# Expert routing: one-hot list building for the slot inversion split into four half-size parts over two alternating buffers

A Trainium2 kernel in raw Bass, reviewed for correctness before it was run.

## The reference

~~~python
import numpy as np
import jax
import jax.numpy as jnp
def _softmax(x, axis=-1):
    return jax.nn.softmax(x, axis=axis)
def _gelu(x):
    return jax.nn.gelu(x, approximate=True)
def _silu(x):
    return jax.nn.silu(x)
def _sigmoid(x):
    return jax.nn.sigmoid(x)
def _layernorm(x, axis=-1, eps=1e-05):
    m = jnp.mean(x, axis=axis, keepdims=True)
    v = jnp.var(x, axis=axis, keepdims=True)
    return (x - m) / jnp.sqrt(v + eps)
def _scatter_add(tgt, idx, src, axis=0):
    return tgt.at[idx].add(src)
def _segment_sum(src, seg, n):
    return jax.ops.segment_sum(src, seg, n)
kernel_name = 'mk_flamingo_gated_d2_seqx_r8_5b5477'
def setup_inputs(seed: int=0):
    np.random.seed(seed)
    _w = jnp.asarray
    def _rec_inputs():
        import jax
        import jax.numpy as jnp
        _rk = jax.random.key(seed)
        x = 7.22e-05 + 1 * jax.random.normal(jax.random.fold_in(_rk, 1), (32, 128, 128), jnp.float32)
        _lenS = 128 - jax.random.randint(jax.random.fold_in(_rk, 7), (32,), 0, max(1, 128 // 4) + 1, jnp.int32)
        _lenS2 = 128 - jax.random.randint(jax.random.fold_in(_rk, 8), (32,), 0, max(1, 128 // 4) + 1, jnp.int32)
        _ctx_1024P = jax.random.normal(jax.random.fold_in(_rk, 11), (32, 16, 128), jnp.float32)
        _ctx_1024c = jax.random.dirichlet(jax.random.fold_in(_rk, 511), 0.3 * jnp.ones((16,), jnp.float32), (32, 128))
        _ctx_1024t = jnp.einsum('bsk,bkd->bsd', _ctx_1024c, _ctx_1024P)
        _ctx_1024t = _ctx_1024t * jax.lax.rsqrt(jnp.mean(jnp.square(_ctx_1024t)) + 1e-12) * 0.953939
        ctx_1024 = 4.13588e-05 + 0.999923 * (_ctx_1024t + 0.3 * jax.random.normal(jax.random.fold_in(_rk, 611), (32, 128, 128), jnp.float32))
        _validS = jnp.arange(128)[None, :] < _lenS[:, None]
        _validS2 = jnp.arange(128)[None, :] < _lenS2[:, None]
        _causal = jnp.tril(jnp.ones((128, 128), dtype=bool))
        mask_Bx1xSxS2_ik1 = jnp.where(jnp.broadcast_to(_validS2[:, None, None, :], (32, 1, 128, 128)), 1, 0).astype(jnp.int32)
        _g = jax.random.normal(jax.random.fold_in(_rk, 9001), (2, 2), jnp.float32)
        _g = jnp.sign(_g) * jnp.maximum(jnp.abs(_g), 1.0) + (_g == 0) * 1.0
        g_xattn = _g[0]
        g_ffn = _g[1]
        return (x, ctx_1024, mask_Bx1xSxS2_ik1, g_xattn, g_ffn)
    x, ctx_1024, mask_Bx1xSxS2_ik1, g_xattn, g_ffn = _rec_inputs()
    def _L0_xattn_setup():
        import jax, jax.numpy as jnp
        import numpy as np
        D_MODEL = 128
        N_HEADS = 16
        D_K = D_MODEL // N_HEADS
        NEG = -1000000000.0
        key = jax.random.key(seed)
        k1, k2, k3, k4 = jax.random.split(key, 4)
        B, S = (4, 256)
        query = jax.random.normal(k1, (B, S, D_MODEL), dtype=jnp.float32)
        key_t = jax.random.normal(k2, (B, S, D_MODEL), dtype=jnp.float32)
        value = jax.random.normal(k3, (B, S, D_MODEL), dtype=jnp.float32)
        mask = jax.random.randint(k4, (B, 1, S, S), 0, 2, dtype=jnp.int32)
        return {'query': query, 'key': key_t, 'value': value, 'mask': mask}
    _L0_xattn_all = _L0_xattn_setup()
    _L0_xattn_in = {k: v for k, v in _L0_xattn_all.items() if k in ()}
    del _L0_xattn_all
    def _L0_ffn_setup():
        import jax, jax.numpy as jnp
        import numpy as np
        D_MODEL, D_FF, N_EXPERTS, TOP_K = (128, 512, 8, 2)
        key = jax.random.key(seed)
        k0, k1, k2, k3 = jax.random.split(key, 4)
        x = jax.random.normal(k0, (2, 256, D_MODEL), dtype=jnp.float32)
        Wg = jax.random.normal(k1, (D_MODEL, N_EXPERTS), dtype=jnp.float32) * 0.02
        W1 = jax.random.normal(k2, (N_EXPERTS, D_MODEL, D_FF), dtype=jnp.float32) * 0.02
        b1 = jnp.zeros((N_EXPERTS, D_FF), dtype=jnp.float32)
        W2 = jax.random.normal(k3, (N_EXPERTS, D_FF, D_MODEL), dtype=jnp.float32) * 0.02
        b2 = jnp.zeros((N_EXPERTS, D_MODEL), dtype=jnp.float32)
        return {'x': x, 'Wg': Wg, 'W1': W1, 'b1': b1, 'W2': W2, 'b2': b2}
    _L0_ffn_all = _L0_ffn_setup()
    _L0_ffn_in = {k: v for k, v in _L0_ffn_all.items() if k in ('Wg', 'W1', 'b1', 'W2', 'b2')}
    del _L0_ffn_all
    def _L1_xattn_setup():
        import jax, jax.numpy as jnp
        import numpy as np
        B, S, D, NH = (2, 256, 128, 8)
        DH = D // NH
        EPS = 1e-06
        LN_EPS = 1e-05
        def _mlstm_cell(q, k, v, igate_w, igate_b, fgate_w, fgate_b, ln_scale):
            Slen = q.shape[0]
            ifg = jnp.concatenate([q, k, v], axis=-1)
            ig = (ifg @ igate_w.T + igate_b).T
            fg = (ifg @ fgate_w.T + fgate_b).T
            qh = q.reshape(Slen, NH, DH).transpose(1, 0, 2)
            kh = k.reshape(Slen, NH, DH).transpose(1, 0, 2)
            vh = v.reshape(Slen, NH, DH).transpose(1, 0, 2)
            log_f = jax.nn.log_sigmoid(fg)
            cs = jnp.cumsum(log_f, axis=1)
            fg_mat = cs[:, :, None] - cs[:, None, :]
            mask = jnp.tril(jnp.ones((Slen, Slen), dtype=bool))
            log_fg_mat = jnp.where(mask, fg_mat, -jnp.inf)
            log_D = log_fg_mat + ig[:, None, :]
            max_log_D = jnp.max(log_D, axis=-1, keepdims=True)
            D_mat = jnp.exp(log_D - max_log_D)
            qk = jnp.einsum('hsd,htd->hst', qh, kh) / np.sqrt(DH)
            C = qk * D_mat
            normalizer = jnp.maximum(jnp.abs(C.sum(axis=-1, keepdims=True)), jnp.exp(-max_log_D))
            h = jnp.einsum('hst,htd->hsd', C / (normalizer + EPS), vh)
            h = h.transpose(1, 0, 2).reshape(Slen, D)
            mu = h.mean(axis=-1, keepdims=True)
            var = h.var(axis=-1, keepdims=True)
            return (h - mu) / jnp.sqrt(var + LN_EPS) * ln_scale
        key = jax.random.key(seed)
        ks = jax.random.split(key, 8)
        rnd = lambda k, sh, s=1.0: jax.random.normal(k, sh, dtype=jnp.float32) * s
        return {'q': rnd(ks[0], (B, S, D)), 'k': rnd(ks[1], (B, S, D)), 'v': rnd(ks[2], (B, S, D)), 'igate_w': rnd(ks[3], (NH, 3 * D), 0.02), 'igate_b': jnp.linspace(3.0, 6.0, NH, dtype=jnp.float32), 'fgate_w': rnd(ks[4], (NH, 3 * D), 0.02), 'fgate_b': rnd(ks[5], (NH,), 0.3162278), 'ln_scale': jnp.ones((D,), dtype=jnp.float32)}
    _L1_xattn_all = _L1_xattn_setup()
    _L1_xattn_in = {k: v for k, v in _L1_xattn_all.items() if k in ('igate_w', 'igate_b', 'fgate_w', 'fgate_b', 'ln_scale')}
    del _L1_xattn_all
    def _L1_ffn_setup():
        import jax, jax.numpy as jnp
        import numpy as np
        D_MODEL = 128
        D_HIDDEN = 512
        NUM_EXPERT = 8
        TOP_K = 2
        B, N = (1, 1024)
        def _expert_mlp(x, W1, b1, W2, b2, W3, b3):
            h = jax.nn.gelu(jnp.einsum('bnd,dh->bnh', x, W1) + b1, approximate=False)
            h = jax.nn.gelu(jnp.einsum('bnh,hk->bnk', h, W2) + b2, approximate=False)
            return jnp.einsum('bnh,hd->bnd', h, W3) + b3
        key = jax.random.key(seed)
        ks = jax.random.split(key, 8)
        s1 = 1.0 / np.sqrt(D_MODEL)
        s2 = 1.0 / np.sqrt(D_HIDDEN)
        return {'x': jax.random.normal(ks[0], (B, N, D_MODEL), jnp.float32), 'expert_tokens': jax.random.normal(ks[1], (NUM_EXPERT, D_MODEL), jnp.float32), 'W1': jax.random.normal(ks[2], (NUM_EXPERT, D_MODEL, D_HIDDEN), jnp.float32) * s1, 'b1': jnp.zeros((NUM_EXPERT, D_HIDDEN), jnp.float32), 'W2': jax.random.normal(ks[3], (NUM_EXPERT, D_HIDDEN, D_HIDDEN), jnp.float32) * s2, 'b2': jnp.zeros((NUM_EXPERT, D_HIDDEN), jnp.float32), 'W3': jax.random.normal(ks[4], (NUM_EXPERT, D_HIDDEN, D_MODEL), jnp.float32) * s2, 'b3': jnp.zeros((NUM_EXPERT, D_MODEL), jnp.float32)}
    _L1_ffn_all = _L1_ffn_setup()
    _L1_ffn_in = {k: v for k, v in _L1_ffn_all.items() if k in ('expert_tokens', 'W1', 'b1', 'W2', 'b2', 'W3', 'b3')}
    del _L1_ffn_all
    return {'x': x, 'ctx_1024': ctx_1024, 'mask_Bx1xSxS2_ik1': mask_Bx1xSxS2_ik1, 'g_xattn': g_xattn, 'g_ffn': g_ffn, 'L0_ffn_Wg': _L0_ffn_in['Wg'], 'L0_ffn_W1': _L0_ffn_in['W1'], 'L0_ffn_b1': _L0_ffn_in['b1'], 'L0_ffn_W2': _L0_ffn_in['W2'], 'L0_ffn_b2': _L0_ffn_in['b2'], 'L1_xattn_igate_w': _L1_xattn_in['igate_w'], 'L1_xattn_igate_b': _L1_xattn_in['igate_b'], 'L1_xattn_fgate_w': _L1_xattn_in['fgate_w'], 'L1_xattn_fgate_b': _L1_xattn_in['fgate_b'], 'L1_xattn_ln_scale': _L1_xattn_in['ln_scale'], 'L1_ffn_expert_tokens': _L1_ffn_in['expert_tokens'], 'L1_ffn_W1': _L1_ffn_in['W1'], 'L1_ffn_b1': _L1_ffn_in['b1'], 'L1_ffn_W2': _L1_ffn_in['W2'], 'L1_ffn_b2': _L1_ffn_in['b2'], 'L1_ffn_W3': _L1_ffn_in['W3'], 'L1_ffn_b3': _L1_ffn_in['b3']}
def reference(x, ctx_1024, mask_Bx1xSxS2_ik1, g_xattn, g_ffn, L0_ffn_Wg, L0_ffn_W1, L0_ffn_b1, L0_ffn_W2, L0_ffn_b2, L1_xattn_igate_w, L1_xattn_igate_b, L1_xattn_fgate_w, L1_xattn_fgate_b, L1_xattn_ln_scale, L1_ffn_expert_tokens, L1_ffn_W1, L1_ffn_b1, L1_ffn_W2, L1_ffn_b2, L1_ffn_W3, L1_ffn_b3):
    import jax
    import jax.numpy as jnp
    def _L0_xattn_ref(query, key, value, mask):
        import jax, jax.numpy as jnp
        import numpy as np
        D_MODEL = 128
        N_HEADS = 16
        D_K = D_MODEL // N_HEADS
        NEG = -1000000000.0
        B, S, _ = query.shape
        q = query.reshape(B, S, N_HEADS, D_K).transpose(0, 2, 1, 3)
        k = key.reshape(B, S, N_HEADS, D_K).transpose(0, 2, 1, 3)
        v = value.reshape(B, S, N_HEADS, D_K).transpose(0, 2, 1, 3)
        scale = jnp.asarray(np.sqrt(D_K), dtype=q.dtype)
        scores = jnp.einsum('bhqd,bhkd->bhqk', q, k) / scale
        scores = jnp.where(mask == 0, jnp.asarray(NEG, scores.dtype), scores)
        attn = jax.nn.softmax(scores, axis=-1)
        out = jnp.einsum('bhqk,bhkd->bhqd', attn, v)
        return out.transpose(0, 2, 1, 3).reshape(B, S, D_MODEL)
    def _L0_ffn_ref(x, Wg, W1, b1, W2, b2):
        import jax, jax.numpy as jnp
        import numpy as np
        D_MODEL, D_FF, N_EXPERTS, TOP_K = (128, 512, 8, 2)
        B = x.shape[:-1]
        xs = x.reshape(-1, x.shape[-1])
        T = xs.shape[0]
        gate_logits = xs @ Wg
        weights, sel = jax.lax.top_k(gate_logits, TOP_K)
        weights = jax.nn.softmax(weights.astype(jnp.float32), axis=1).astype(x.dtype)
        h = jax.nn.relu(jnp.einsum('td,edf->etf', xs, W1) + b1[:, None, :])
        out_e = jnp.einsum('etf,efd->etd', h, W2) + b2[:, None, :]
        tok = jnp.arange(T)
        picked = out_e[sel, tok[:, None]]
        out = jnp.einsum('tk,tkd->td', weights, picked)
        return out.reshape(*B, x.shape[-1])
    def _L1_xattn_ref(q, k, v, igate_w, igate_b, fgate_w, fgate_b, ln_scale):
        import jax, jax.numpy as jnp
        import numpy as np
        B, S, D, NH = (2, 256, 128, 8)
        DH = D // NH
        EPS = 1e-06
        LN_EPS = 1e-05
        def _mlstm_cell(q, k, v, igate_w, igate_b, fgate_w, fgate_b, ln_scale):
            Slen = q.shape[0]
            ifg = jnp.concatenate([q, k, v], axis=-1)
            ig = (ifg @ igate_w.T + igate_b).T
            fg = (ifg @ fgate_w.T + fgate_b).T
            qh = q.reshape(Slen, NH, DH).transpose(1, 0, 2)
            kh = k.reshape(Slen, NH, DH).transpose(1, 0, 2)
            vh = v.reshape(Slen, NH, DH).transpose(1, 0, 2)
            log_f = jax.nn.log_sigmoid(fg)
            cs = jnp.cumsum(log_f, axis=1)
            fg_mat = cs[:, :, None] - cs[:, None, :]
            mask = jnp.tril(jnp.ones((Slen, Slen), dtype=bool))
            log_fg_mat = jnp.where(mask, fg_mat, -jnp.inf)
            log_D = log_fg_mat + ig[:, None, :]
            max_log_D = jnp.max(log_D, axis=-1, keepdims=True)
            D_mat = jnp.exp(log_D - max_log_D)
            qk = jnp.einsum('hsd,htd->hst', qh, kh) / np.sqrt(DH)
            C = qk * D_mat
            normalizer = jnp.maximum(jnp.abs(C.sum(axis=-1, keepdims=True)), jnp.exp(-max_log_D))
            h = jnp.einsum('hst,htd->hsd', C / (normalizer + EPS), vh)
            h = h.transpose(1, 0, 2).reshape(Slen, D)
            mu = h.mean(axis=-1, keepdims=True)
            var = h.var(axis=-1, keepdims=True)
            return (h - mu) / jnp.sqrt(var + LN_EPS) * ln_scale
        return jax.vmap(lambda qq, kk, vv: _mlstm_cell(qq, kk, vv, igate_w, igate_b, fgate_w, fgate_b, ln_scale))(q, k, v)
    def _L1_ffn_ref(x, expert_tokens, W1, b1, W2, b2, W3, b3):
        import jax, jax.numpy as jnp
        import numpy as np
        D_MODEL = 128
        D_HIDDEN = 512
        NUM_EXPERT = 8
        TOP_K = 2
        B, N = (1, 1024)
        def _expert_mlp(x, W1, b1, W2, b2, W3, b3):
            h = jax.nn.gelu(jnp.einsum('bnd,dh->bnh', x, W1) + b1, approximate=False)
            h = jax.nn.gelu(jnp.einsum('bnh,hk->bnk', h, W2) + b2, approximate=False)
            return jnp.einsum('bnh,hd->bnd', h, W3) + b3
        scores = jnp.einsum('bnd,ed->bne', x, expert_tokens)
        _, topk_idx = jax.lax.top_k(scores, TOP_K)
        outputs = jnp.zeros_like(x)
        num_expert = W1.shape[0]
        for i in range(num_expert):
            w = jnp.mean((topk_idx == i).astype(x.dtype), axis=-1, keepdims=True)
            y = _expert_mlp(x, W1[i], b1[i], W2[i], b2[i], W3[i], b3[i])
            outputs = outputs + y * w
        return outputs
    x = x + jnp.tanh(g_xattn[0]) * _L0_xattn_ref(_layernorm(x, axis=-1), ctx_1024, ctx_1024, mask_Bx1xSxS2_ik1)
    x = x + jnp.tanh(g_ffn[0]) * _L0_ffn_ref(_layernorm(x, axis=-1), L0_ffn_Wg, L0_ffn_W1, L0_ffn_b1, L0_ffn_W2, L0_ffn_b2)
    x = x + jnp.tanh(g_xattn[1]) * _L1_xattn_ref(_layernorm(x, axis=-1), ctx_1024, ctx_1024, L1_xattn_igate_w, L1_xattn_igate_b, L1_xattn_fgate_w, L1_xattn_fgate_b, L1_xattn_ln_scale)
    x = x + jnp.tanh(g_ffn[1]) * _L1_ffn_ref(_layernorm(x, axis=-1), L1_ffn_expert_tokens, L1_ffn_W1, L1_ffn_b1, L1_ffn_W2, L1_ffn_b2, L1_ffn_W3, L1_ffn_b3)
    return x
_drawn_inputs = setup_inputs
def setup_inputs(seed=0):
    import zlib
    import numpy as np
    out = dict(_drawn_inputs(seed))
    spreads = {'g_ffn': (-1.0, 0.6),
     'L0_ffn_b1': (0.0, 0.1),
     'L0_ffn_b2': (0.0, 0.1),
     'L1_xattn_ln_scale': (1.0, 0.2),
     'L1_ffn_b1': (0.0, 0.417),
     'L1_ffn_b2': (0.0, 0.288),
     'L1_ffn_b3': (0.0, 0.1)}
    factors = {}
    for name, (base, spread) in spreads.items():
        noise = np.random.default_rng([zlib.crc32(name.encode()), seed]).standard_normal(out[name].shape)
        drawn = base * np.exp(spread * noise) if base else spread * noise
        out[name] = jnp.asarray(drawn.astype(out[name].dtype))
    for name, factor in factors.items():
        out[name] = (out[name] * factor).astype(out[name].dtype)
    return out
~~~

## The kernel before

This version passed the check below.

Parts that the change does not touch are left out, as marked.

~~~python
import concourse.bass as bass
from concourse import mybir
from contextlib import ExitStack
F32 = mybir.dt.float32
F32R = mybir.dt.float32r
BF16 = mybir.dt.bfloat16
I32 = mybir.dt.int32
U32 = mybir.dt.uint32
ALU = mybir.AluOpType
ACT = mybir.ActivationFunctionType
AX = mybir.AxisListType
P = 128
B = 32
E = 8
F = 512
FC = F // P
NH0, DH0 = 16, 8
NH1, DH1 = 8, 16
TOPK = 2
NT = TOPK * B + E
UPTO = ''
LN_EPS = 1e-5
NORM_EPS = 1e-6
BIG = 1e9
CF_ID, CF_UPI, CF_IOTA, CF_P, CF_E, CF_THR, CF_J, CF_U, CF_W = 0, 128, 256, 384, 385, 641, 897, 969, 1041
CB_ID, CB_UPS, CB_ONE, CB_TRI, CB_SEL, CB_T, CB_SELM, CB_W = 0, 128, 256, 384, 512, 544, 608, 616
def constants():
    import numpy as np
    p = np.arange(P)
    cf = np.zeros((P, CF_W), np.float32)
    cf[:, CF_ID:CF_ID + P] = np.eye(P)
    cf[:, CF_UPI:CF_UPI + P] = p[:, None] <= p[None, :]
    cf[:, CF_IOTA:CF_IOTA + P] = p
    cf[:, CF_P] = p
    cf[:, CF_E:CF_E + E * B] = np.repeat(np.arange(E), B)
    cf[:, CF_THR:CF_THR + E * B] = np.tile(np.arange(B) * P, E)
    cf[:, CF_J:CF_J + NT] = np.arange(NT)
    cf[:, CF_U:CF_U + NT] = (np.arange(NT) - (NT - 1)) * P + p[:, None]
    cb = np.zeros((P, CB_W), np.float32)
    cb[:, CB_ID:CB_ID + P] = np.eye(P)
    cb[:, CB_UPS:CB_UPS + P] = p[:, None] < p[None, :]
    cb[:, CB_ONE:CB_ONE + P] = 1
    cb[:, CB_TRI:CB_TRI + P] = np.where(p[:, None] <= p[None, :], 0, -1e30)
    cb[:, CB_SEL:CB_SEL + 32] = (p[:, None] % 32 == np.arange(32)) & (p[:, None] < 96)
    cb[:, CB_T:CB_T + TOPK * B] = np.arange(TOPK * B) + 1
    cb[:, CB_SELM:CB_SELM + 8] = -((p[:, None] % 8 == np.arange(8)) & (p[:, None] % 64 < 24)).astype(np.float32)
    return cf, cb
def wait(eng, sem, value):
    if not isinstance(value, int) or value > 0:
# ... lines 50 to 98 left out
def build(nc, cf_d, cb_d, x_d, ctx_d, mask_d, gx_d, gf_d, wg0_d, w01_d, b01_d, w02_d, b02_d, igw_d,
          igb_d, fgw_d, fgb_d, lns_d, tok_d, w11_d, b11_d, w12_d, b12_d, w13_d, b13_d, out_d):
    def dram(name, shape, dt=F32):
        return nc.dram_tensor(name, shape, dt).ap()
    xn_d = [dram("normed0", (B * P, P)), dram("normed1", (B * P, P))]
    y_d = [dram(f"results{l}", ((NT + TOPK * B) * P, P)) for l in range(2)]
    keep = ExitStack()
    def sb(stack, name, shape, dt=F32):
        return stack.enter_context(nc.sbuf_tensor(name, shape, dt))
    def ps(stack, name, shape=(P, 512), dt=F32):
        return stack.enter_context(nc.psum_tensor(name, list(shape), dt))
    def sem(stack, name):
        return stack.enter_context(nc.semaphore(name))
    cf = sb(keep, "cf", [P, CF_W])
    cb = sb(keep, "cb", [P, CB_W], BF16)
    xs = sb(keep, "xs", [P, B, P])
    cx = sb(keep, "cx", [P, B, P])
# ... lines 116 to 127 left out
    wt = sb(keep, "wt", [P, B, 2])
    dst = sb(keep, "dst", [P, NT], I32)
    src = sb(keep, "src", [P, NT], I32)
    texp = sb(keep, "texp", [P, NT], I32)
    junk = [sb(keep, "junk_v", [P, 32]), sb(keep, "junk_g", [P, 32])]
    fences = [0, 0]
# ... lines 134 to 136 left out
    def gfence(g):
        fences[1] = (fences[1] + 1) % 32
        g.tensor_tensor(junk[1][:, fences[1]:fences[1] + 1], half[:], half[:], ALU.mult)
    ident = cf[:, CF_ID:CF_ID + P]
    identb = cb[:, CB_ID:CB_ID + P]
    identb4 = identb.unsqueeze(1).broadcast_to([P, 4, P])
    w01 = wts[:, 0:E * F].rearrange("p (e f) -> p e f", e=E)
    w02 = wts[:, E * F:2 * E * F].rearrange("p (e c d) -> p e c d", e=E, c=FC)
    w12 = wts[:, 2 * E * F:].rearrange("p (e c f) -> p e c f", e=E, c=FC)
    s_w, s_small = sem(keep, "weights_in"), sem(keep, "small_in")
    with ExitStack() as st:
# ... lines 148 to 152 left out
        with nc.Block() as block:
            @block.sync
            def _(sp):
                sp.dma_start(cf[:], cf_d).then_inc(s_c, 16)
                sp.dma_start(cbf[:], cb_d).then_inc(s_c, 16)
                for n, bd in enumerate((b01_d, b11_d, b12_d)):
                    sp.dma_start(braw[n * E * FC:(n + 1) * E * FC, :], bd.rearrange("e (c p) -> (e c) p", p=P)).then_inc(s_b, 16)
                for to, row, arrived in ((gts[:, 0:2], gx_d, s_gt), (gts[:, 2:4], gf_d, s_gt), (lnsc[:], lns_d, s_gt),
                                         (gbias[:, 0, :], igb_d, s_small), (gbias[:, 1, :], fgb_d, s_small)):
                    sp.dma_start(to, row.rearrange("(a n) -> a n", a=1).broadcast_to([P, row.shape[0]])).then_inc(arrived, 16)
                sp.dma_start(wr[0][:], wg0_d).then_inc(s_gt, 16)
                for to, bd in zip(bout, (b02_d, b13_d)):
                    sp.dma_start(to[:], bd.rearrange("e d -> (e d)").rearrange("(a n) -> a n", a=1).broadcast_to([P, E * P])).then_inc(s_w, 16)
            @block.scalar
            def _(act):
# ... lines 168 to 184 left out
            def _(v):
                v.wait_ge(s_c, 32)
                v.tensor_copy(cb[:], cbf[:])
                v.wait_ge(s_bt, 1)
                v.tensor_copy(bT[:], pb[:, 0:3 * E * FC])
# ... lines 190 to 214 left out
    def act_xnT(act, o):
        def stage(i, k, h):
            act.wait_ge(o["xn_t"], i + 1)
            nc.scalar.activation(o["xnT"][:, k % 2, :], o["ps"][:, 0:P], ACT.Copy).then_inc(o["xnT_ready"], 1)
        return stage
    def dve_top(v, o):
# ... lines 221 to 237 left out
    HR = 64
    def head_of(g, t):
        return 2 * (4 * (g // 2) + t) + g % 2
    with ExitStack() as st:
# ... lines 242 to 280 left out
        with nc.Block() as block:
# ... lines 282 to 330 left out
            def _(v):
# ... lines 332 to 350 left out
                def query(i, k, h):
# ... lines 352 to 360 left out
                    r = qr[:].rearrange("p (h d) -> p h d", d=DH0)
                    yield from ch.step(v.tensor_copy(qx[:, k, :, 0:24].rearrange("p h (n d) -> p h n d", n=3), q.unsqueeze(2).broadcast_to([P, NH0, 3, DH0])))
                    yield from ch.step(v.tensor_tensor(r, q, qx[:, k, :, 0:8], ALU.subtract))
                    yield from ch.step(v.tensor_copy(qx[:, k, :, 24:40].rearrange("p h (n d) -> p h n d", n=2), r.unsqueeze(2).broadcast_to([P, NH0, 2, DH0])))
                    ch.end()
                    v.tensor_tensor(qx[:, k, :, 40:48], r, qx[:, k, :, 24:32], ALU.subtract).then_inc(s["qx_ready"], 1)
# ... lines 367 to 381 left out
                def attended(i, k, h):
# ... lines 383 to 386 left out
                    for a in range(2):
                        last = v.tensor_tensor(at[:].rearrange("p (a t b) d -> p a b t d", a=2, b=2)[:, a],
                                               ov[:, 8 * a:8 * a + 8, 0:DH0].rearrange("p (b t) d -> p b t d", b=2),
                                               rd[:, 8 * a:8 * a + 8].rearrange("p (b t) -> p b t", b=2).unsqueeze(3).broadcast_to([P, 2, 4, DH0]), ALU.mult)
                    last.then_inc(s["o_read"], 1)
                    yield
# ... lines 393 to 408 left out
            def _(act):
                def operand(n, i, k):
                    act.wait_ge(s["qk_t"], 2 * i + n + 1)
                    wait(act, s["s2_done"], 4 * i - 12)
                    nc.scalar.activation((qT, kT)[n][:, k].rearrange("p a b -> p (a b)"), pqk[:], ACT.Copy).then_inc(s["qk_ready"], 1)
                def max_rows(i, k, h):
                    act.wait_ge(s["m_t"], i + 1)
                    wait(act, s["s2_done"], 4 * i - 4)
                    nc.scalar.activation(mT[:, k % 2, :], pqk[:, 0:P], ACT.Copy).then_inc(s["mT_ready"], 1)
                def exps(i, k, h):
                    for g in range(4):
                        act.wait_ge(s["s2_done"], 4 * i + g + 1)
                        if g == 0:
                            wait(act, s["av_done"], i - 1)
                        nc.scalar.activation(pr[:, k % 2, g, :], p2[g % 2][:], ACT.Exp, scale=float(DH0) ** -0.5).then_inc(s["exp_done"], 1)
                def weighted(i, k, h):
                    act.wait_ge(s["av_done"], i + 1)
                    wait(act, s["out_t"], i - 1)
                    nc.scalar.activation(ao[:, k % 2, :], po[:], ACT.Copy).then_inc(s["ao_ready"], 1)
                skewed(act, B, [(1, lambda i, k, h: operand(0, i, k)), (1, lambda i, k, h: operand(1, i, k)), (-1, exps),
                                (-5, act_xnT(act, o)), (-2, weighted), (0, max_rows)], unroll=4, slots=4)
            @block.tensor
            def _(pe):
                mm = nc.tensor.matmul
                def first(i, k, h):
                    pe.wait_ge(s["qk_ready"], 2 * i + 2)
                    pe.wait_ge(s["mask_ready"], i + 1)
                    for g in range(4):
                        wait(pe, s["max_done"], 4 * i + g - 1)
                        mm(p1[g % 2][:].rearrange("p (t k) -> p t k", t=4), identb,
                           mb[:, bass.ds(i, 1), :].broadcast_to([P, 4, P]), start=True, stop=True)
                        rows = slice(HR * (g % 2), HR * (g % 2) + HR)
                        for t in range(4):
# ... lines 442 to 453 left out
                def turn_m(i, k, h):
                    pe.wait_ge(s["m_ready"], i + 1)
                    pe.wait_ge(s["qk_ready"], min(2 * i + 4, 2 * B) if isinstance(i, int) else 2 * i + 4)
                    nc.tensor.transpose(pqk[:, 0:P], m3[:].rearrange("p g t -> p (g t)"), identb).then_inc(s["m_t"], 1)
                def second(i, k, h):
                    pe.wait_ge(s["mT_ready"], i + 1)
                    for g in range(4):
                        wait(pe, s["exp_done"], 4 * i + g - 1)
                        mm(p2[g % 2][:].rearrange("p (t k) -> p t k", t=4), mb[:, bass.ds(i, 1), :].rearrange("p a k -> p (a k)"),
                           identb4, start=True, stop=True)
                        rows = slice(HR * (g % 2), HR * (g % 2) + HR)
                        for t in range(4):
                            to = p2[g % 2][:, t * P:(t + 1) * P]
                            j = 4 * (g // 2) + t
                            mm(to, kT[rows, k, j, :], qT[rows, k, j, :], start=False, stop=False, skip_group_check=True)
                            last = mm(to, cb[rows, CB_SELM + j:CB_SELM + j + 1].broadcast_to([HR, P]), mT[rows, k % 2, :],
                                      start=False, stop=True, skip_group_check=True)
                        last.then_inc(s["s2_done"], 1)
                def weigh(i, k, h):
                    pe.wait_ge(s["exp_done"], 4 * i + 4)
                    pe.wait_ge(s["vx_ready"], i + 1)
                    wait(pe, s["ao_ready"], i)
                    for g in range(4):
                        for t in range(4):
                            last = mm(po[32 * t:32 * t + 32, g * P:(g + 1) * P], vx[:, k % 2, head_of(g, t), :],
                                      pr[:, k % 2, g, t * P:(t + 1) * P], start=True, stop=True)
                    last.then_inc(s["av_done"], 1)
                def turn_out(i, k, h):
                    pe.wait_ge(s["ao_ready"], i + 1)
                    wait(pe, s["o_read"], i)
                    for g in range(4):
                        last = nc.tensor.transpose(pv[:, g * P:(g + 1) * P], ao[:, k % 2, g * P:(g + 1) * P], ident)
                    last.then_inc(s["out_t"], 1)
                skewed(pe, B, [(-6, pe_score(pe, o, 0)), (-3, turn_out), (1, lambda i, k, h: turn(0, i, k)), (0, first),
                               (1, lambda i, k, h: turn(1, i, k)), (-1, second), (-5, pe_xnT(pe, o)), (-2, weigh), (0, turn_m)],
                       unroll=4, slots=4)
    if UPTO == "A":
        return keep
    def route(l):
        with ExitStack() as st:
            def t(name, shape, dt=F32):
                return sb(st, f"{name}_r{l}", shape, dt)
            one = t("one", [P, E * B])
            oh = [t("oh0", [P, E, B]), t("oh1", [P, E, B])]
            sel = t("sel", [P, E, B], BF16)
            pre = t("pre", [P, E, B])
            tot = t("tot", [P, E, B])
            run = t("run", [P, E, B])
            exc = t("exc", [P, E, B])
            cmp = t("cmp", [P, E, B])
            cnt, nte, end, off = [t(n, [P, E]) for n in ("cnt", "nte", "end", "off")]
            slf = t("slf", [P, B, 2])
            slot = t("slot", [P, B, 2], I32)
            dsti = t("dsti", [P, NT], I32)
            unused = t("unused", [P, NT])
            hi = t("hi", [P, B, 2], I32)
            lo = t("lo", [P, B, 2], I32)
            hif, lof = t("hif", [P, B, 2]), t("lof", [P, B, 2])
            cmpj = t("cmpj", [P, NT, E])
            tef = t("tef", [P, NT])
            H = B
            ohlo = t("ohlo", [P, H, P], BF16)
            ohhi = t("ohhi", [P, H, NT], BF16)
            rhs = t("rhs", [P, H, 2, NT], BF16)
            srcf = t("srcf", [P, NT])
            wx = t("wx", [P, B])
            pp, pt, pi = [ps(st, f"{n}_r{l}") for n in ("pp", "pt", "pi")]
            s_st, s_sel, s_pre, s_hi, s_rhs, s_inv = [sem(st, f"{n}_r{l}") for n in
                ("route_step", "sel_ready", "prefix_done", "ohhi_ready", "lists_ready", "inverse_done")]
            if l == 0:
                s_wx, s_we = sem(st, "gap_ready"), sem(st, "gap_exp")
            with nc.Block() as block:
                @block.tensor
                def _(pe):
                    pe.wait_ge(s_sel, 1)
                    se = sel[:].rearrange("p e t -> p (e t)")
                    nc.tensor.matmul(pp[:, 0:E * B], cb[:, CB_UPS:CB_UPS + P], se, start=True, stop=True)
                    nc.tensor.matmul(pt[:, 0:E * B], cb[:, CB_ONE:CB_ONE + P], se, start=True, stop=True).then_inc(s_pre, 1)
                    for part in range(TOPK * B // H):
                        pe.wait_ge(s_rhs, 2 * part + 2)
                        for m in range(H):
                            last = nc.tensor.matmul(pi[:, 0:2 * NT], ohlo[:, m, :], rhs[:, m].rearrange("p a j -> p (a j)"),
                                                    start=(part == 0 and m == 0), stop=(part == TOPK * B // H - 1 and m == H - 1))
                        last.then_inc(s_inv, 1)
                @block.scalar
                def _(act):
                    if l == 0:
                        act.wait_ge(s_wx, 1)
                        nc.scalar.activation(wx[:], wx[:], ACT.Exp).then_inc(s_we, 1)
                    for part in range(TOPK * B // H):
                        act.wait_ge(s_hi, part + 1)
                        nc.scalar.activation(rhs[:, :, 1, :], ohhi[:], ACT.Copy, scale=cf[:, CF_P:CF_P + 1]).then_inc(s_rhs, 1)
                @block.vector
                def _(v):
                    ch = Chain(v, s_st, 0, None)
                    tt, ts = v.tensor_tensor, v.tensor_scalar
                    eb = cf[:, CF_E:CF_E + E * B].rearrange("p (e t) -> p e t", e=E)
                    for k in range(2):
                        ch(tt(oh[k][:], topi[:, :, k].unsqueeze(1).broadcast_to([P, E, B]), eb, ALU.is_equal))
                    tt(sel[:], oh[0][:], oh[1][:], ALU.add).then_inc(s_sel, 1)
                    if l == 0:
                        tt(wx[:], topv[:, :, 1], topv[:, :, 0], ALU.subtract).then_inc(s_wx, 1)
                        v.wait_ge(s_we, 1)
                        ch(ts(wt[:, :, 1], wx[:], 1.0, None, ALU.add))
                        ch(v.reciprocal(wt[:, :, 0], wt[:, :, 1]))
                        ch(tt(wt[:, :, 1], wx[:], wt[:, :, 0], ALU.mult))
                        ch(ts(wt[:].rearrange("p t k -> p (t k)"), wt[:].rearrange("p t k -> p (t k)"), gts[:, 2:3], None, ALU.mult))
                    else:
                        ch(v.memset(wt[:], 1.0 / TOPK))
                        ch(ts(wt[:].rearrange("p t k -> p (t k)"), wt[:].rearrange("p t k -> p (t k)"), gts[:, 3:4], None, ALU.mult))
                    ch(v.memset(one[:], 1.0))
                    v.wait_ge(s_pre, 1)
                    ch(v.tensor_copy(pre[:].rearrange("p e t -> p (e t)"), pp[:, 0:E * B]))
                    ch(v.tensor_copy(tot[:].rearrange("p e t -> p (e t)"), pt[:, 0:E * B]))
                    ch(v.tensor_tensor_scan(run[:].rearrange("p e t -> p (e t)"), one[:], tot[:].rearrange("p e t -> p (e t)"),
                                            0.0, ALU.mult, ALU.add))
                    ch(tt(exc[:], run[:], tot[:], ALU.subtract))
                    ch(tt(cnt[:], run[:, :, B - 1], exc[:, :, 0], ALU.subtract))
                    ch(tt(cmp[:], cnt[:].unsqueeze(2).broadcast_to([P, E, B]),
                          cf[:, CF_THR:CF_THR + E * B].rearrange("p (e t) -> p e t", e=E), ALU.is_gt))
                    ch(v.tensor_reduce(nte[:], cmp[:], AX.X, ALU.add))
                    ch(v.tensor_tensor_scan(end[:], one[:, 0:E], nte[:], 0.0, ALU.mult, ALU.add))
                    ch(tt(off[:], end[:], nte[:], ALU.subtract))
                    ch(v.scalar_tensor_tensor(off[:], off[:], float(P), exc[:, :, 0], ALU.mult, ALU.subtract))
                    ch(tt(pre[:], pre[:], exc[:], ALU.add))
                    ch(tt(pre[:], pre[:], off[:].unsqueeze(2).broadcast_to([P, E, B]), ALU.add))
                    for k in range(2):
                        ch(tt(oh[k][:], oh[k][:], pre[:], ALU.mult))
                        ch(v.tensor_reduce(slf[:, :, k], oh[k][:].rearrange("p e t -> p t e"), AX.X, ALU.add))
                    ch(v.tensor_copy(slot[:], slf[:]))
                    ch(ts(hi[:], slot[:], 7, None, ALU.arith_shift_right))
                    ch(ts(lo[:], slot[:], P - 1, None, ALU.bitwise_and))
                    ch(v.tensor_copy(hif[:], hi[:]))
                    ch(v.tensor_copy(lof[:], lo[:]))
                    jb = cf[:, CF_J:CF_J + NT]
                    ch(tt(cmpj[:], end[:].unsqueeze(1).broadcast_to([P, NT, E]), jb.unsqueeze(2).broadcast_to([P, NT, E]), ALU.is_le))
                    ch(v.tensor_reduce(tef[:], cmpj[:], AX.X, ALU.add))
                    ch(ts(tef[:], tef[:], float(E - 1), None, ALU.min))
                    ch(v.tensor_copy(texp[:], tef[:]))
                    lf = lof[:].rearrange("p t k -> p (t k)")
                    hf = hif[:].rearrange("p t k -> p (t k)")
                    for part in range(TOPK * B // H):
                        ms = slice(part * H, (part + 1) * H)
                        wait(v, s_inv, part)
                        tt(ohhi[:], hf[:, ms].unsqueeze(2).broadcast_to([P, H, NT]), jb.unsqueeze(1).broadcast_to([P, H, NT]),
                           ALU.is_equal).then_inc(s_hi, 1)
                        ch(tt(ohlo[:], lf[:, ms].unsqueeze(2).broadcast_to([P, H, P]),
                              cf[:, CF_IOTA:CF_IOTA + P].unsqueeze(1).broadcast_to([P, H, P]), ALU.is_equal))
                        v.wait_ge(s_hi, part + 1)
                        tt(rhs[:, :, 0, :], ohhi[:], cb[:, CB_T + part * H:CB_T + (part + 1) * H].unsqueeze(2).broadcast_to([P, H, NT]),
                           ALU.mult).then_inc(s_rhs, 1)
                        v.wait_ge(s_rhs, 2 * part + 2)
                    v.wait_ge(s_inv, TOPK * B // H)
                    ch(ts(srcf[:], pi[:, 0:NT], float(P), None, ALU.mult))
                    ch(tt(srcf[:], srcf[:], pi[:, NT:2 * NT], ALU.add))
                    ch(ts(unused[:], srcf[:], 0.0, None, ALU.is_equal))
                    ch(tt(unused[:], unused[:], cf[:, CF_U:CF_U + NT], ALU.mult))
                    ch(tt(unused[:], unused[:], srcf[:], ALU.add))
                    ch(ts(unused[:], unused[:], float((NT - 1) * P), None, ALU.add))
                    ch(v.tensor_copy(dst[:], unused[:]))
                    ch(ts(srcf[:], srcf[:], float(-P), 0.0, ALU.add, ALU.max))
                    ch(v.tensor_copy(dsti[:], srcf[:]))
                    ch(ts(src[:], dsti[:], 8, 7, ALU.arith_shift_right, ALU.logical_shift_left))
                    ch(ts(dsti[:], dsti[:], P - 1, None, ALU.bitwise_and))
                    ch(tt(src[:], src[:], dsti[:], ALU.bitwise_or))
                    ch.end()
    route(0)
    if UPTO == "R":
        return keep
    def experts(l, hidden, w_out, fn, layer0, loads=()):
        L = len(hidden)
        with ExitStack() as st:
            ix, iy = sb(st, f"ix_f{l}", [P, 2], I32), sb(st, f"iy_f{l}", [P, 2], I32)
            xg = sb(st, f"xg_f{l}", [P, 2, P])
            act_in = [sb(st, f"in{n}_f{l}", [P, 2, (F if n else P)]) for n in range(L + 1)]
            mats = hidden + [(w_out, FC)]
            cols = [F] * L + [P]
            wb = [sb(st, f"w{n}_f{l}", [P, 2, c * cols[n]]) for n, (_, c) in enumerate(mats)]
            bb = [sb(st, f"b{n}_f{l}", [P, 2, FC]) for n in range(L)] + [sb(st, f"b{L}_f{l}", [P, 2, P])]
            y = sb(st, f"y_f{l}", [P, 2, P])
            ptr = ps(st, f"pt_f{l}")
            pmm = [ps(st, f"pm{n}_f{l}") for n in range(L + 1)]
            s_g = [sem(st, f"gathered{k}_f{l}") for k in range(2)]
            s_o = [sem(st, f"stored{k}_f{l}") for k in range(2)]
            s_ix, s_t = sem(st, f"index_ready_f{l}"), sem(st, f"turned_f{l}")
            s_ld = sem(st, f"loaded_f{l}") if loads else None
            s_in = [sem(st, f"input_ready{n}_f{l}") for n in range(L + 1)]
            s_w = [sem(st, f"weights_ready{n}_f{l}") for n in range(L + 1)]
            s_m = [sem(st, f"product{n}_f{l}") for n in range(L + 1)]
            s_y = sem(st, f"result_ready_f{l}")
            with nc.Block() as block:
                @block.gpsimd
                def _(g):
                    def gather(i, k, h):
                        wait(g, s_t, i - 1)
                        g.tensor_tensor(ix[:, k:k + 1], src[:, bass.ds(i, 1)], none[:], ALU.add).then_inc(s_ix, 1)
                        wait_apart(g, s_ix, i + 1, gfence)
                        g.indirect_dma_start(xg[:, k, :], None, xn_d[l], bass.IndirectOffsetOnAxis(ix[:, k:k + 1], axis=0)).then_inc(s_g[k], 16)
                    def scatter(i, k, h):
                        wait_apart(g, s_y, 2 * i + 2, gfence)
                        g.indirect_dma_start(y_d[l], bass.IndirectOffsetOnAxis(iy[:, k:k + 1], axis=0), y[:, k, :], None).then_inc(s_o[k], 16)
                    skewed(g, NT, [(L + 2, gather), (-1, scatter)])
                    for k in range(2):
                        g.wait_ge(s_o[k], 16 * NT // 2)
                @block.tensor
                def _(pe):
                    mm = nc.tensor.matmul
                    def turn(i, k, h):
                        pe.wait_ge(s_g[k], 16 * (h + 1))
                        wait(pe, s_in[0], i)
                        nc.tensor.transpose(ptr[:, 0:P], xg[:, k, :], ident).then_inc(s_t, 1)
                    def layer(n):
# ... lines 666 to 677 left out
                    def output(i, k, h):
# ... lines 679 to 684 left out
                        last.then_inc(s_m[L], 1)
                    skewed(pe, NT, [(L + 1, turn)] + [(L - n, layer(n)) for n in range(L)] + [(0, output)], unroll=4)
                @block.scalar
                def _(act):
                    def activate(n):
# ... lines 690 to 696 left out
                        return stage
                    skewed(act, NT, [(L - n, activate(n)) for n in range(L)])
                @block.vector
                def _(v):
# ... lines 701 to 718 left out
                    def result(i, k, h):
# ... lines 720 to 722 left out
                        nc.vector.tensor_copy(iy[:, k:k + 1], dst[:, bass.ds(i, 1)]).then_inc(s_y, 1)
                    skewed(v, NT, [(L + 1, inputs)] + [(L - n + 1, weights(n)) for n in range(L + 1)] + [(0, result)], unroll=4)
                @block.sync
                def _(sp):
# ... lines 727 to 741 left out
    with ExitStack() as st:
# ... lines 743 to 754 left out
        with nc.Block() as block:
            @block.sync
            def _(sp):
# ... lines 758 to 760 left out
                def load(i, k, h):
                    wait(sp, s["x_added"], i - 1)
                    sp.dma_start(yg[:, k], y_d[0][bass.ds(NT * P + i * (TOPK * P), TOPK * P), :].rearrange("(n p) d -> p n d", n=TOPK)).then_inc(s_g[k], 16)
                skewed(sp, B, [(2, load)])
                sp.wait_ge(s["w_in"], 16 * (E + 1))
# ... lines 766 to 823 left out
            def _(act):
                def context(i, k, h):
                    wait(act, s["turned"], i - 1)
                    nc.scalar.activation(cT_in[:, k, :], cx[:, bass.ds(i, 1), :].rearrange("p a d -> p (a d)"), ACT.Copy).then_inc(s_ctx, 1)
                skewed(act, B, [(0, context)])
    with ExitStack() as st:
        def t(name, shape=(P, B * NH1), dt=F32):
            return sb(st, name + "_g", list(shape), dt)
        ig, fg, ab, l1, mn, lf, cs, a, ac, nac, mm_ = [t(n) for n in ("ig", "fg", "ab", "l1", "mn", "lf", "cs", "a", "ac", "nac", "mm")]
        AT = t("AT", (P, 2, P))
        one = t("one", (P, P))
# ... lines 835 to 841 left out
        with nc.Block() as block:
            @block.scalar
            def _(act):
                act.wait_ge(s["abs_ready"], 1)
                nc.scalar.activation(l1[:], ab[:], ACT.Exp, scale=-1.0).then_inc(s["exp_done"], 1)
                act.wait_ge(s["exp_done"], 1)
                nc.scalar.activation(l1[:], l1[:], ACT.Ln, bias=1.0).then_inc(s["exp_done"], 1)
                act.wait_ge(s["m_ready"], 1)
                nc.scalar.activation(enm[:].rearrange("p b h -> p (b h)"), mm_[:], ACT.Exp, scale=-1.0).then_inc(s["exp_done"], 1)
            @block.vector
            def _(v):
                ch = Chain(v, s["step"], 0, None)
                tt = v.tensor_tensor
                bh = lambda x: x[:].rearrange("p (b h) -> p b h", b=B)
                bb = lambda n: gbias[:, n, :].unsqueeze(1).broadcast_to([P, B, NH1])
                ch(tt(bh(fg), gall[:, 1], bb(1), ALU.add))
                v.scalar_tensor_tensor(ab[:], fg[:], -1.0, fg[:], ALU.mult, ALU.max).then_inc(s["abs_ready"], 1)
                ch(tt(bh(ig), gall[:, 0], bb(0), ALU.add))
                ch(v.tensor_scalar(mn[:], fg[:], 0.0, None, ALU.min))
                ch(v.memset(one[:], 1.0))
                v.wait_ge(s["exp_done"], 2)
                tt(lf[:], mn[:], l1[:], ALU.subtract).then_inc(s["lf_ready"], 1)
                v.wait_ge(s["pe_done"], 1)
                ch(v.tensor_copy(cs[:], pcs[:, 0:B * NH1]))
                tt(a[:], ig[:], cs[:], ALU.subtract).then_inc(s["a_ready"], 1)
                v.wait_ge(s["pe_done"], 2)
                for n in range(2):
                    v.tensor_tensor_scan(AT[:, n, :], one[:], paT[:, n * P:(n + 1) * P], -3e38, ALU.mult, ALU.max).then_inc(s["AT_ready"], 1)
                v.wait_ge(s["pe_done"], 3)
                ch(v.tensor_copy(ac[:], pAc[:, 0:B * NH1]))
                tt(mm_[:], cs[:], ac[:], ALU.add).then_inc(s["m_ready"], 1)
                ch(v.tensor_scalar(nac[:], ac[:], -1.0, None, ALU.mult))
                for x, to in ((a, parts), (nac, nparts)):
                    g4 = lambda y: y[:].rearrange("p (g c) -> p g c", c=4 * NH1)
                    ch(v.tensor_copy(to[:, :, 0, :], g4(x)))
                    ch(tt(g4(res), g4(x), to[:, :, 0, :], ALU.subtract))
                    ch(v.tensor_copy(to[:, :, 1, :], g4(res)))
                    ch(tt(g4(res), g4(res), to[:, :, 1, :], ALU.subtract))
                    v.tensor_copy(to[:, :, 2, :], g4(res)).then_inc(s["parts_ready"], 1)
                    v.wait_ge(s["parts_ready"], 1 if to is parts else 2)
# ... lines 882 to 885 left out
            def _(pe):
                pe.wait_ge(s["lf_ready"], 1)
                nc.tensor.matmul(pcs[:, 0:B * NH1], cf[:, CF_UPI:CF_UPI + P], lf[:], start=True, stop=True).then_inc(s["pe_done"], 1)
                pe.wait_ge(s["a_ready"], 1)
                nc.tensor.transpose(paT[:, 0:P], a[:, 0:P], ident)
# ... lines 891 to 901 left out
    QR = 6 * DH1
    with ExitStack() as st:
# ... lines 904 to 909 left out
        D = sb(st, "D_c", [P, 2, 2, 4 * P])
        C = sb(st, "C_c", [P, 2, 2, 4 * P])
# ... lines 912 to 925 left out
        with nc.Block() as block:
# ... lines 927 to 957 left out
            def _(v):
                v.wait_ge(s["init"], 1)
                def query(i, k, h):
# ... lines 961 to 963 left out
                    r = qr[:].rearrange("p (h d) -> p h d", d=DH1)
                    spread = lambda x, n: x.unsqueeze(2).broadcast_to([P, NH1, n, DH1])
                    ch = Chain(v, s["q_step"], i, 4)
                    yield from ch.step(v.tensor_scalar(qn[:], xs[:, bass.ds(i, 1), :].rearrange("p a d -> p (a d)"), mo[:, 0:1], mo[:, 1:2],
# ... lines 968 to 981 left out
                def divide(i, k, h):
# ... lines 983 to 991 left out
                    v.tensor_tensor(hh[:, k].rearrange("p (t r) d -> p r t d", r=2),
                                    ov[:, :, 0:DH1].rearrange("p (r t) d -> p r t d", r=2),
                                    rt(den[:]).unsqueeze(3).broadcast_to([P, 2, 4, DH1]), ALU.mult).then_inc(s["h_read"], 1)
                    yield
                    wait_apart(v, s["h_read"], i + 1, vfence)
# ... lines 997 to 1019 left out
            def _(act):
                def operand(n, i, k):
                    act.wait_ge(s["qk_t"], 2 * i + n + 1)
                    wait(act, s["s_done"], 2 * i - 2)
                    nc.scalar.activation((qT, kT)[n][:, k].rearrange("p a b -> p (a b)"), pqk[0:QR, :], ACT.Copy).then_inc(s["qk_ready"], 1)
                def decays(i, k, h):
                    for r in range(2):
# ... lines 1027 to 1030 left out
                def weighted(i, k, h):
                    act.wait_ge(s["h_done"], i + 1)
                    wait(act, s["out_t"], i - 1)
                    nc.scalar.activation(ao[:, k, :], po[:, 0:2 * P], ACT.Copy).then_inc(s["ao_ready"], 1)
                def repeats(i, k, h):
                    act.wait_ge(s["k_parts"], i + 1)
                    nc.scalar.activation(kx[:, k, :, 3 * DH1:5 * DH1], kx[:, k, :, 0:2 * DH1], ACT.Copy)
                    nc.scalar.activation(kx[:, k, :, 5 * DH1:], kx[:, k, :, 0:DH1], ACT.Copy).then_inc(s["kx_ready"], 1)
                skewed(act, B, [(0, decays), (1, lambda i, k, h: operand(0, i, k)), (-1, weighted), (1, lambda i, k, h: operand(1, i, k)),
                                (-5, act_xnT(act, o)), (2, repeats)])
            @block.tensor
            def _(pe):
                mm = nc.tensor.matmul
                h4 = lambda x: x.rearrange("p (t k) -> p t k", t=4)
                def exponents(i, k, h):
                    for r in range(2):
                        wait(pe, s["D_ready"], 2 * i + r - 1)
                        c0 = (i % 4) * NH1 + r
                        grp = i // 4
                        mm(h4(pd[r][:]), identb, cb[:, CB_TRI:CB_TRI + P].unsqueeze(1).broadcast_to([P, 4, P]), start=True, stop=True)
                        mm(h4(pd[r][:]), aT3[:, bass.ds(grp, 1), :].rearrange("p g s -> p (g s)"),
                           cb[0:96, bass.ds(CB_SEL + c0, 4, 2)].unsqueeze(2).broadcast_to([96, 4, P]), start=False, stop=True, skip_group_check=True)
                        for t in range(4):
                            last = mm(pd[r][:, t * P:(t + 1) * P], cb[0:96, bass.ds(CB_SEL + c0 + 2 * t, 1)].broadcast_to([96, P]),
                                      nT3[:, bass.ds(grp, 1), :].rearrange("p g s -> p (g s)"), start=False, stop=True, skip_group_check=True)
                        last.then_inc(s["d_done"], 1)
# ... lines 1057 to 1092 left out
    with ExitStack() as st:
        PARTS = 4
# ... lines 1095 to 1101 left out
        with nc.Block() as block:
            @block.sync
            def _(sp):
                for c in range(PARTS):
                    for b in range(c * per, (c + 1) * per, per // 2):
                        at = (NT + b * TOPK) * P
                        sp.dma_start(yg[:, b:b + per // 2].rearrange("p b n d -> p (b n) d"),
                                     y_d[1][at:at + per // 2 * TOPK * P, :].rearrange("(m p) d -> p m d", p=P)).then_inc(s_g[c], 16)
# ... lines 1110 to 1131 left out
INS = ['x', 'ctx_1024', 'mask_Bx1xSxS2_ik1', 'g_xattn', 'g_ffn', 'L0_ffn_Wg', 'L0_ffn_W1', 'L0_ffn_b1', 'L0_ffn_W2', 'L0_ffn_b2',
       'L1_xattn_igate_w', 'L1_xattn_igate_b', 'L1_xattn_fgate_w', 'L1_xattn_fgate_b', 'L1_xattn_ln_scale',
       'L1_ffn_expert_tokens', 'L1_ffn_W1', 'L1_ffn_b1', 'L1_ffn_W2', 'L1_ffn_b2', 'L1_ffn_W3', 'L1_ffn_b3']
def kernel(**inputs):
# ... lines 1136 to 1139 left out
    arrays, args = {}, []
    cf, cb = constants()
    for name, a in [("const_f32", cf), ("const_small", cb)] + [(n, np.ascontiguousarray(inputs[n])) for n in INS]:
        arrays[f"in_{name}"] = a
        args.append(nc.dram_tensor(f"in_{name}", a.shape, mybir.dt.from_np(a.dtype), kind="ExternalInput").ap())
    args.append(nc.dram_tensor("out_0", (B, P, P), F32, kind="ExternalOutput").ap())
# ... lines 1146 to 1149 left out
~~~

## The change

The routing stage inverts the token-to-slot map by multiplying one-hot matrices on the tensor engine, with the vector and scalar engines building the operands. The change halves the part size to `H = B // 2`. It gives `ohlo`, `ohhi` and `rhs` two halves selected by `part % 2`, in the same SBUF space. The vector engine can then build part n+1 while the tensor engine multiplies part n, waiting only for the product from two parts earlier, and its wait for the scalar engine at the end of each part is dropped.

~~~diff
--- before.py
+++ after.py
@@ -510,12 +510,12 @@
             lo = t("lo", [P, B, 2], I32)
             hif, lof = t("hif", [P, B, 2]), t("lof", [P, B, 2])
             cmpj = t("cmpj", [P, NT, E])
             tef = t("tef", [P, NT])
-            H = B
-            ohlo = t("ohlo", [P, H, P], BF16)
-            ohhi = t("ohhi", [P, H, NT], BF16)
-            rhs = t("rhs", [P, H, 2, NT], BF16)
+            H = B // 2
+            ohlo2 = t("ohlo", [P, 2, H, P], BF16)
+            ohhi2 = t("ohhi", [P, 2, H, NT], BF16)
+            rhs2 = t("rhs", [P, 2, H, 2, NT], BF16)
             srcf = t("srcf", [P, NT])
             wx = t("wx", [P, B])
             pp, pt, pi = [ps(st, f"{n}_r{l}") for n in ("pp", "pt", "pi")]
             s_st, s_sel, s_pre, s_hi, s_rhs, s_inv = [sem(st, f"{n}_r{l}") for n in
@@ -531,9 +531,9 @@
                     nc.tensor.matmul(pt[:, 0:E * B], cb[:, CB_ONE:CB_ONE + P], se, start=True, stop=True).then_inc(s_pre, 1)
                     for part in range(TOPK * B // H):
                         pe.wait_ge(s_rhs, 2 * part + 2)
                         for m in range(H):
-                            last = nc.tensor.matmul(pi[:, 0:2 * NT], ohlo[:, m, :], rhs[:, m].rearrange("p a j -> p (a j)"),
+                            last = nc.tensor.matmul(pi[:, 0:2 * NT], ohlo2[:, part % 2, m, :], rhs2[:, part % 2, m].rearrange("p a j -> p (a j)"),
                                                     start=(part == 0 and m == 0), stop=(part == TOPK * B // H - 1 and m == H - 1))
                         last.then_inc(s_inv, 1)
                 @block.scalar
                 def _(act):
@@ -541,9 +541,9 @@
                         act.wait_ge(s_wx, 1)
                         nc.scalar.activation(wx[:], wx[:], ACT.Exp).then_inc(s_we, 1)
                     for part in range(TOPK * B // H):
                         act.wait_ge(s_hi, part + 1)
-                        nc.scalar.activation(rhs[:, :, 1, :], ohhi[:], ACT.Copy, scale=cf[:, CF_P:CF_P + 1]).then_inc(s_rhs, 1)
+                        nc.scalar.activation(rhs2[:, part % 2, :, 1, :], ohhi2[:, part % 2], ACT.Copy, scale=cf[:, CF_P:CF_P + 1]).then_inc(s_rhs, 1)
                 @block.vector
                 def _(v):
                     ch = Chain(v, s_st, 0, None)
                     tt, ts = v.tensor_tensor, v.tensor_scalar
@@ -593,17 +593,17 @@
                     lf = lof[:].rearrange("p t k -> p (t k)")
                     hf = hif[:].rearrange("p t k -> p (t k)")
                     for part in range(TOPK * B // H):
                         ms = slice(part * H, (part + 1) * H)
-                        wait(v, s_inv, part)
-                        tt(ohhi[:], hf[:, ms].unsqueeze(2).broadcast_to([P, H, NT]), jb.unsqueeze(1).broadcast_to([P, H, NT]),
+                        wait(v, s_inv, part - 1)
+                        ohlo, ohhi, rhs = ohlo2[:, part % 2], ohhi2[:, part % 2], rhs2[:, part % 2]
+                        tt(ohhi, hf[:, ms].unsqueeze(2).broadcast_to([P, H, NT]), jb.unsqueeze(1).broadcast_to([P, H, NT]),
                            ALU.is_equal).then_inc(s_hi, 1)
-                        ch(tt(ohlo[:], lf[:, ms].unsqueeze(2).broadcast_to([P, H, P]),
+                        ch(tt(ohlo, lf[:, ms].unsqueeze(2).broadcast_to([P, H, P]),
                               cf[:, CF_IOTA:CF_IOTA + P].unsqueeze(1).broadcast_to([P, H, P]), ALU.is_equal))
                         v.wait_ge(s_hi, part + 1)
-                        tt(rhs[:, :, 0, :], ohhi[:], cb[:, CB_T + part * H:CB_T + (part + 1) * H].unsqueeze(2).broadcast_to([P, H, NT]),
+                        tt(rhs[:, :, 0, :], ohhi, cb[:, CB_T + part * H:CB_T + (part + 1) * H].unsqueeze(2).broadcast_to([P, H, NT]),
                            ALU.mult).then_inc(s_rhs, 1)
-                        v.wait_ge(s_rhs, 2 * part + 2)
                     v.wait_ge(s_inv, TOPK * B // H)
                     ch(ts(srcf[:], pi[:, 0:NT], float(P), None, ALU.mult))
                     ch(tt(srcf[:], srcf[:], pi[:, NT:2 * NT], ALU.add))
                     ch(ts(unused[:], srcf[:], 0.0, None, ALU.is_equal))
~~~

## The check

The check is the build for the chip, then a run in the instruction-level simulator with its race detector on. The run must end, and the outputs must be finite and agree with the reference within bounds. The ways it can end:

A. it passes
B. a data race: two accesses to the same memory (SBUF, PSUM or DRAM) that nothing orders, a PSUM bank conflict among them
C. a semaphore race: a wait that different increments can meet, or an increment or clear that is not ordered with a wait and can change what the wait sees
D. deadlock or hang: instructions wait on each other for ever, whether the build finds the cycle, the simulator stops, or the run times out
E. NaN or inf turns up in an output or on the way
F. wrong values: finite, but they differ from the reference by more than the check allows
G. a read of memory that was never written or still holds another tile's data, or an access out of bounds
H. the build refuses the kernel: no space, an operand or instruction that the hardware rules do not allow, or a check of the builder such as low-precision accumulation
I. the chip stops the program with an error

## The review, before the run

**Shapes and space.** `H` is 16, so there are `TOPK * B // H` = 4 parts. `[P, 2, 16, P]`, `[P, 2, 16, NT]` and `[P, 2, 16, 2, NT]` take the same bytes as the old tiles with H = 32. The slices `ohlo2[:, part % 2, m, :]` ([128,128]) and `rhs2[:, part % 2, m]` flattened to 144 columns are legal. The scalar output `rhs2[:, part % 2, :, 1, :]` and its input `ohhi2[:, part % 2]` are both [128,16,72]. `CB_T + part * H` ends at 544 + 64 = 608, which is inside the table. Safe.

**PSUM.** There are 64 matmuls into `pi[:, 0:144]`. `start` is set only at part 0, m 0 and `stop` only at part 3, m 15. The vector engine reads after `v.wait_ge(s_inv, TOPK * B // H)` = 4, which is the total of the increments. Safe.

**`s_hi`.** Only the vector engine increments it, once per part. The scalar engine and the vector engine wait for `part + 1`. With a single in-order producer, running ahead does no harm. Safe.

**`ohlo`.** The write goes through `ch(...)` before the `rhs` product that increments `s_rhs`. Part p+2 rewrites the half after `wait(v, s_inv, part - 1)`, so part 2 waits for 1 and part 3 for 2. Those are the products that read that half. Safe.

**`s_rhs`.** Two engines increment it: the vector engine after half 0 of the pair dimension, the scalar engine after half 1. The tensor engine waits with `pe.wait_ge(s_rhs, 2 * part + 2)`.

In the old code, part 1 on the vector engine began behind `wait(v, s_inv, 1)`. The scalar engine's part 1 hung on `s_hi` from that same point. No third increment could exist before the tensor engine had passed its wait for 2, so the count 2 meant one increment from each engine.

In the new code, the vector engine's trip runs as follows.
- Part 0: `wait(v, s_inv, -1)` is skipped and `s_rhs` gets V0.
- Part 1: `wait(v, s_inv, 0)` is also skipped, because `wait` only acts on values above 0. The vector engine writes the other half and `s_rhs` gets V1.
- It stops only at part 2, on `s_inv >= 1`.

Nothing between V0 and V1 waits for the scalar engine. `v.wait_ge(s_hi, part + 1)` is the vector engine's own semaphore, and the end-of-part `s_rhs` wait is gone. V0 + V1 = 2 therefore meets the tensor engine's first wait with A0 still outstanding. The tensor engine would read `rhs2[:, 0, m]` while the scalar engine has not written `[:, 0, :, 1, :]`.

The same holds one part later. V0 + V1 + V2 + A0 = 4 meets the wait for part 1 without A1.

The weakness spreads to `ohhi2`. The vector engine's part 2 overwrites half 0, ordered against the scalar engine's part 0 read only through `s_inv >= 1`. That order rests on `s_rhs >= 2` implying A0.

**Timing.** The scalar copy of 1152 elements takes roughly 1.2 µs. The vector engine has a 2048-element `ohlo` and the `rhs` product still to do after `s_hi`. A0 will normally land before V0, so the simulated numbers should be right and no unwritten bytes read. What remains is the ordering itself: the wait can be met by different sets of increments, and V1 is unordered with the wait for 2. Separate semaphores per producer, or keeping the removed wait, would close it.

**Numerics.** Positions 0..127 and the `CB_T` numbers 1..64 are exact in bf16, and accumulation is in fp32. Unchanged.

**Least trusted place:** `s_rhs`, shared by two producers, now that the vector engine may run one part ahead.

A 10%, B 10%, C 75%, D 1%, E 0.5%, F 1%, G 1%, H 1%, I 0.5%

Forecast: C

## The result

The version failed with a semaphore race.

~~~text
SemaphoreRace: DVE (I-4702) increments semaphore 151:lists_ready_r0 from 3 to 4 and is not ordered after PE (I-4544)'s wait for it >= 2, which can be met by Activation (I-4616) (incremented it to 1) and also by this update: on hardware the wait may pass after either.
~~~

## The repair

A later version passed the same check. Against the failing version:

~~~diff
--- before.py
+++ after.py
@@ -512,43 +512,44 @@
             cmpj = t("cmpj", [P, NT, E])
             tef = t("tef", [P, NT])
             H = B // 2
             ohlo2 = t("ohlo", [P, 2, H, P], BF16)
             ohhi2 = t("ohhi", [P, 2, H, NT], BF16)
             rhs2 = t("rhs", [P, 2, H, 2, NT], BF16)
             srcf = t("srcf", [P, NT])
             wx = t("wx", [P, B])
             pp, pt, pi = [ps(st, f"{n}_r{l}") for n in ("pp", "pt", "pi")]
-            s_st, s_sel, s_pre, s_hi, s_rhs, s_inv = [sem(st, f"{n}_r{l}") for n in
-                ("route_step", "sel_ready", "prefix_done", "ohhi_ready", "lists_ready", "inverse_done")]
+            s_st, s_sel, s_pre, s_hi, s_rhs, s_tok, s_inv = [sem(st, f"{n}_r{l}") for n in
+                ("route_step", "sel_ready", "prefix_done", "ohhi_ready", "tile_lists_ready", "token_lists_ready", "inverse_done")]
             if l == 0:
                 s_wx, s_we = sem(st, "gap_ready"), sem(st, "gap_exp")
             with nc.Block() as block:
                 @block.tensor
                 def _(pe):
                     pe.wait_ge(s_sel, 1)
                     se = sel[:].rearrange("p e t -> p (e t)")
                     nc.tensor.matmul(pp[:, 0:E * B], cb[:, CB_UPS:CB_UPS + P], se, start=True, stop=True)
                     nc.tensor.matmul(pt[:, 0:E * B], cb[:, CB_ONE:CB_ONE + P], se, start=True, stop=True).then_inc(s_pre, 1)
                     for part in range(TOPK * B // H):
-                        pe.wait_ge(s_rhs, 2 * part + 2)
+                        pe.wait_ge(s_rhs, part + 1)
+                        pe.wait_ge(s_tok, part + 1)
                         for m in range(H):
                             last = nc.tensor.matmul(pi[:, 0:2 * NT], ohlo2[:, part % 2, m, :], rhs2[:, part % 2, m].rearrange("p a j -> p (a j)"),
                                                     start=(part == 0 and m == 0), stop=(part == TOPK * B // H - 1 and m == H - 1))
                         last.then_inc(s_inv, 1)
                 @block.scalar
                 def _(act):
                     if l == 0:
                         act.wait_ge(s_wx, 1)
                         nc.scalar.activation(wx[:], wx[:], ACT.Exp).then_inc(s_we, 1)
                     for part in range(TOPK * B // H):
                         act.wait_ge(s_hi, part + 1)
-                        nc.scalar.activation(rhs2[:, part % 2, :, 1, :], ohhi2[:, part % 2], ACT.Copy, scale=cf[:, CF_P:CF_P + 1]).then_inc(s_rhs, 1)
+                        nc.scalar.activation(rhs2[:, part % 2, :, 1, :], ohhi2[:, part % 2], ACT.Copy, scale=cf[:, CF_P:CF_P + 1]).then_inc(s_tok, 1)
                 @block.vector
                 def _(v):
                     ch = Chain(v, s_st, 0, None)
                     tt, ts = v.tensor_tensor, v.tensor_scalar
                     eb = cf[:, CF_E:CF_E + E * B].rearrange("p (e t) -> p e t", e=E)
                     for k in range(2):
                         ch(tt(oh[k][:], topi[:, :, k].unsqueeze(1).broadcast_to([P, E, B]), eb, ALU.is_equal))
                     tt(sel[:], oh[0][:], oh[1][:], ALU.add).then_inc(s_sel, 1)
                     if l == 0:
~~~

## Which parts matter

Each of these was run through the same check:

- only the part of the repair at lines 521 to 522 (from `s_st, s_sel, s_pre, s_hi, s_rhs, s_inv = [sem(st, f"{n}_r{l}") for n i`) of the failing version: failed with a semaphore race ("SemaphoreRace: DVE (I-4702) increments semaphore 151:tile_lists_ready_r0 from 3 to 4 and is not ordered after PE (I-4544)'s wait for it >= 2, which can be met by Activation (I-4616) (incremented it to 1) and also by this update: on hardware the wait may pass after either.")
- the repair without its part at lines 533 to 533 (from `pe.wait_ge(s_rhs, 2 * part + 2)`) of the failing version: failed with a data race ("RaceCondition: Single-core race (core 0) / READ(rhs_r0) without proper synchronization with prior op WRITE(rhs_r0) which is Activation instruction #298, but this READ is only synchronized with Activation instructions through #297. / Prior Instruction I-4616 : ACT Activation wait:S[ohhi_ready_r0]>=1 out=[dt.bfloat16@rhs_r0_set+72:[[4608, 128], [144, 16], [1, 72]]] in=[dt.bfloat16@ohhi_r0_set:[[2304, 128], [1, 1152]], 0, dt.float32@cf_set+384:[[1041, 128], [1, 1]], 0] func=ActivationFunctionType.Copy  update:S[token_lists_ready_r0]++1")
- the repair without its part at lines 545 to 545 (from `nc.scalar.activation(rhs2[:, part % 2, :, 1, :], ohhi2[:, part % 2], A`) of the failing version: failed with a semaphore race ("SemaphoreRace: DVE (I-4701) increments semaphore 151:tile_lists_ready_r0 from 1 to 2 and is not ordered after PE (I-4544)'s wait for it >= 1, which can be met by Activation (I-4620) (incremented it to 1) and also by this update: on hardware the wait may pass after either.")

## Why

**The fault.** `s_rhs` has two producers. The vector engine increments it after writing `rhs[:, :, 0, :]`, and the scalar engine after writing `rhs2[:, part % 2, :, 1, :]`. The tensor engine's `pe.wait_ge(s_rhs, 2 * part + 2)` counts a sum. It is correct only if part 0's two increments must both arrive before any increment of part 1.

The old code guaranteed that. Its part 1 on the vector engine stood behind `wait(v, s_inv, part)`, that is, behind the tensor engine's first product. It also stood behind the closing `v.wait_ge(s_rhs, 2 * part + 2)`.

The change relaxes the first to `wait(v, s_inv, part - 1)` and deletes the second. `wait` acts only on values above 0, so parts 0 and 1 wait for nothing on `s_inv`. The remaining `v.wait_ge(s_hi, part + 1)` waits on the vector engine's own increment. Write Vn and An for part n's increments by the vector and scalar engines. V0 and V1 can then both come before A0, and they already make 2.

**The message.**
- A wait for 2 on `s_rhs` by the tensor engine occurs only at part 0.
- "Activation (I-4616) (incremented it to 1)" is A0. The second partial run prints I-4616 with its wait on `ohhi_ready_r0` at 1, which is `part + 1` for part 0.
- The vector engine's step "from 3 to 4" can only be V1. V0 can have at most A0 before it, since A1 needs the second `s_hi` increment, which the vector engine issues after V0. V2 and later come after `s_inv >= 1`, and so after the tensor engine's first wait.

In the simulated order A0, V0 and A1 preceded V1, so nothing wrong was read on the way to this report. The checker objects because {V0, A0} and {V0, V1} both meet the wait for 2.

**The repair.** It gives the scalar engine its own `s_tok` and makes the tensor engine wait for `part + 1` on each semaphore. Each semaphore then has a single in-order producer, so a count of n can only mean that producer's first n parts. This is a cure: the second wait ties the product to the scalar engine's half of `rhs2`. It also makes `s_inv >= 1` imply A0, which orders the vector engine's rewrite of `ohhi2` half 0 after the scalar engine's read of it.

The runs of parts show what is needed:
- The declaration alone (lines 521–522) leaves the same race under the new name.
- Without the tensor engine's new waits (line 533), `s_rhs` is single-producer, but nothing orders the product after the scalar write. The check reports a data race on `rhs_r0`.
- Without the scalar engine's change (line 545), both engines still increment `s_rhs`, and the race recurs at the wait for 1. `s_tok` would also have no producer, so the tensor engine could never pass its second wait. That run stopped at the race first.

Lines 533 and 545 must change together, and both need the declaration. The halved `H`, the two-half buffers, `part - 1` and the removed vector wait all stay in the passing version. None of them is wrong once the counts are separate.

**Not settled.** Restoring the deleted vector wait on the double-buffered layout was not run. By the code it would hold V1 and A1 back until A0 and V0 had arrived. Whether the checker would accept that is not shown.

## On a chip

The harm is possible on a chip: if the scalar engine fell so far behind that V1 came before A0, the tensor engine could multiply a half of `rhs2` not yet written for that part, which can give wrong source and destination rows (`src` and `dst` both come from `pi`) with no wait failing. The code supports this, together with the Trainium skill's "Trainium Architecture — The Big Picture", which says engines run in parallel and are ordered only by semaphores. In the simulated run A0 came first, and nothing shown measures how often a chip would put V1 before it.

## The review in hindsight

The review was right, for the reason the tool gives. The deciding step was to run the vector engine's trips with real values: `wait(v, s_inv, -1)` and `wait(v, s_inv, 0)` are both skipped, so "V0 + V1 = 2 therefore meets the tensor engine's first wait with A0 still outstanding". Comparing this with the old code, where no third increment could exist before the first wait was passed, showed why the shared semaphore had been safe until then.

It also expected the simulated order to look harmless ("A0 will normally land before V0"). The message agrees, since Activation made the first increment.

One remedy was stated too firmly. "Separate semaphores per producer" is what passed. "or keeping the removed wait, would close it" was never run on this layout. The code gives good reason for the ordering to hold, but the checker's verdict on it is unknown.

## What to carry to other kernels

When double buffering lets a producer run one part ahead, recheck every semaphore that more than one engine increments. A wait on a sum is sound only while no producer's next increment can stand in for another producer's missing one. Count with the look-ahead applied, including waits that vanish because their value is zero or negative. The form that passed here gave each producer its own semaphore and the consumer one wait on each; changing only the producer or only the consumer still failed.
